# A change to a kernel

A Trainium2 kernel in raw Bass. Each change is traced through the code before it is run; then its result is given, and at the end why.

## The inputs

From the reference program:

~~~python
kernel_name = 'mk_conv_preact_d4_conv_nchw256_r4_baff97'
~~~

The reference program's inputs, by name, type and shape:

~~~text
x: float32 [32, 64, 28, 28]
L0_conv_fc1_w: float32 [16, 64]
L0_conv_fc2_w: float32 [256, 16]
L0_conv_fc2_b: float32 [256]
L0_conv_weight: float32 [4, 64, 64, 3, 3]
L1_conv_weight: float32 [64, 64, 3, 3]
L1_conv_w_scale: float32 [4]
L1_conv_ps_scale_p: float32 [4]
L1_conv_ps_scale_n: float32 [4]
L3_conv_w_proj: float32 [192, 64]
L3_conv_b_proj: float32 [192]
L3_conv_gn_w: float32 [64]
L3_conv_gn_b: float32 [64]
L3_conv_w_out: float32 [64, 64]
L3_conv_b_out: float32 [64]
~~~

## The kernel

This version passes the check below. Parts that the changes do not touch are left out, as marked.

~~~python
from contextlib import ExitStack
import numpy as np
import concourse.bass as bass
from concourse import mybir
B, C, H, W = 32, 64, 28, 28
T = H * W
NP = B // 2
HC = H // 2
CH = HC * W
BANK = 512
HID, KEXP = 16, 4
NG, GC = 4, 16
HP, WP = H + 2, W + 2
FLAT = HP * WP - 2
NH, DK = 4, 16
TT = 4 * W
NT = T // TT
NU = NT * NH
DEN_ROWS = 28
EPS = 1e-5
MAGIC = 1.5 * 2.0**23
QN, QP, QW = -128.0, 127.0, 3.0
F32, BF16, F16 = mybir.dt.float32, mybir.dt.bfloat16, mybir.dt.float16
ALU = mybir.AluOpType
ACT = mybir.ActivationFunctionType
AX = mybir.AxisListType
FIELDS = [
# ... lines 28 to 33 left out
AT = {}
# ... lines 35 to 38 left out
PARAMS = _at
# ... lines 40 to 42 left out
ROWS_HM, ROWS_L, ROWS_ALL = DK * 6, DK * 7, DK * 7 + 2
def build(nc, x_in, params, w0_in, w1_in, out):
    ctx = ExitStack()
    with ctx:
        def sb(name, shape, dt=F32):
            return ctx.enter_context(nc.sbuf_tensor(name, shape, dt))
        def sem(name):
            return ctx.enter_context(nc.semaphore(name))
        x = sb("x", [128, NP, T])
        par = sb("par", [128, PARAMS])
        def P(name, rows=128):
            return par[0:rows, AT[name][0]:AT[name][1]]
        bn = sb("bn", [128, 2, 6])
# ... lines 56 to 69 left out
        ARENA = 134 * 1024 // 4
        arena = sb("arena", [128, ARENA])
        cut = [0]
        def part(shape, dt=F32):
            n = int(np.prod(shape[1:])) * mybir.dt.size(dt) // 4
            a = arena[0:shape[0], cut[0]:cut[0] + n]
            cut[0] += n
            assert cut[0] <= ARENA, cut[0]
            if dt is not F32:
                a = a.bitcast(dt)
            names = " ".join("abcde"[:len(shape) - 1])
            if len(shape) > 2:
                a = a.rearrange(f"p ({names}) -> p {names}", **dict(zip("abcde", shape[1:])))
            return a
# ... lines 84 to 114 left out
        row_dct = [part([128, T]) for _ in range(2)]
        row_t = [part([TT, NT, 128]) for _ in range(2)]
        end2 = cut[0]
        cut[0] = 0
        qs = [part([128, NH, T], BF16) for _ in range(4)]
        ks = [part([128, NH, T], BF16) for _ in range(4)]
        vs = [part([TT, NT, NH, 2 * DK]) for _ in range(4)]
        probs = [[part([TT, T]) for _ in range(NH)] for _ in range(2)]
        xs = part([128, T])
        q32 = part([128, T])
        k32 = part([128, T])
        rest = part([128, T])
        q_parts = part([128, 3, T], BF16)
        k_parts = part([128, 3, T], BF16)
        mx = [part([TT, 2, NU]) for _ in range(2)]
        mx_all = part([TT, NU])
        neg32 = part([NU, TT])
        negm = part([NU, 2, TT], BF16)
        heads = [part([128, T]) for _ in range(2)]
        den_packed = part([NH * DEN_ROWS, T // DEN_ROWS])
        den_row = part([NH, T])
        den = part([128, T])
        q_bias = part([128, 1])
        half_b_out = part([128, 1])
        proj = part([128, T])
        gate = part([128, T])
        end3 = cut[0]
        ps = ctx.enter_context(nc.psum_tensor("ps", [128, 8, BANK], F32))
        def two(bank, cols=CH, rows=slice(0, 128)):
            return ps[rows, bank:bank + 2, 0:cols]
        def halves(a):
            return a.rearrange("p (c n) -> p c n", c=2)
        def xp(p):
            return x[:, bass.ds(p, 1), :].rearrange("p a t -> p (a t)")
        def col(a, p):
            return a[:, bass.ds(p, 1)]
        def lin(f, s0, i, per):
            return f(s0) if i is None else i * (f(s0 + per) - f(s0)) + f(s0)
# ... lines 153 to 190 left out
        s_taken = sem("s_taken")
        s_pv = sem("s_pv")
        s_acc = sem("s_acc")
        s_packed = sem("s_packed")
        s_recip = sem("s_recip")
        s_row = sem("s_row")
        s_den = sem("s_den")
        s_head = sem("s_head")
        s_m = sem("s_m")
        s_mf = sem("s_mf")
# ... lines 201 to 204 left out
        s_passed = {e: sem(f"s_passed_{e}".replace(".", "_"))
                    for e in (nc.sync.engine, nc.gpsimd.engine, nc.vector.engine)}
        s_init = sem("s_init")
        block = ctx.enter_context(nc.Block())
        AHEAD = 8
        def has_qk(s):
            return s % 2 == 1 and (s + 3) // 2 < NP
        def has_v(s):
            return s % 2 == 0 and (s + 2) // 2 < NP
        def has_out(s):
            return s % 2 == 0 and s >= 2
        def has_max(s, v):
            return s + 1 + (v + AHEAD) // NU < B
        U_Q, U_K, U_V, U_ACC, U_OUT = 2, 5, 5, 3, 18
        U_RECIP = 8, 16
        U_LAST = NU - AHEAD - 1
        U_MT = U_LAST + 1
        U_NEGM = U_MT + 2
        def ring(s):
            for u in range(NU):
                yield u
                if u == U_Q and has_qk(s):
                    yield "q"
                if u == U_K and has_qk(s):
                    yield "k"
                if u == U_V and has_v(s):
                    yield "v"
                if u == U_OUT and has_out(s):
                    yield "out"
                if u == U_MT and s + 1 < B:
                    yield "mt"
        FIRST = ["q", "k", "v", "mt", "q", "k"]
        def at_ring(s, what):
            return len(FIRST) + sum(len(list(ring(t))) for t in range(s)) + list(ring(s)).index(what)
        def max_units(s, u=0):
            return NU + AHEAD + NU * s + u
        def n_qk(s):
            return 2 + sum(has_qk(t) for t in range(s))
        def n_v(s):
            return 1 + sum(has_v(t) for t in range(s))
        def n_out(s):
            return sum(has_out(t) for t in range(s))
        STACK_DMAS = 6 * NH
        def n_pool(s):
            return 9 * n_qk(s) + 2 * n_out(s)
        STEP_LOOP = 4, B // 4 - 2, 4
        PAIR_LOOP = 4, NP // 2 - 3, 2
        def l3_steps(step, eng):
            for s in range(4):
                step(s, None)
            with eng.Fori(0, STEP_LOOP[1]) as i:
                for j in range(4):
                    step(4 + j, i)
            for s in range(B - 4, B):
                step(s, None)
        def pair_steps(step, eng):
            for p in range(4):
                step(p, None)
            with eng.Fori(0, PAIR_LOOP[1]) as i:
                for j in range(2):
                    step(4 + j, i)
            for p in (NP - 2, NP - 1):
                step(p, None)
        def at_pair(p, i):
            return p if i is None else 2 * i + p
        def wait_apart(eng, semaphore, value):
            eng.wait_ge(semaphore, value)
            if not isinstance(value, int):
                eng.sem_inc(s_passed[eng.engine], 1)
        @block.sync
        def _(sp):
# ... lines 276 to 286 left out
            def shift_step(p, i):
                wait_apart(sp, s_split, lin(lambda q: q + 1, p, i, 2))
                for im in range(2):
                    if p >= 1:
                        wait_apart(sp, s_psum1, lin(lambda q: 8 * (q - 1) + 4 * im + 4, p, i, 2))
                    for g in range(NG):
                        for k in range(2):
                            src = split1[im * C + g * GC:im * C + (g + 1) * GC, k, :]
                            over = bass.AP(src.tensor, src.offset, [list(src.ap)[0], [1, 3], [1, FLAT]])
                            sp.dma_start(shifted[im][k * 3 * GC:(k + 1) * 3 * GC, g, 0:FLAT],
                                         over).then_inc(s_shift[im], 16)
            pair_steps(shift_step, sp)
            def stack(im, s, i):
                to = (s + 3) % 4
                for h in range(NH):
                    r = im * C + h * DK
                    qp, kp = q_parts[r:r + DK, :, :], k_parts[r:r + DK, :, :]
                    for part in range(2):
                        rows = slice(part * 3 * DK, (part + 1) * 3 * DK)
                        sp.dma_start(qs[to][rows, h, :],
                                     qp[:, part:part + 1, :].to_broadcast([DK, 3, T])).then_inc(s_stack[im], 16)
                        sp.dma_start(ks[to][rows, h, :], kp[:, :, :]).then_inc(s_stack[im], 16)
                    sp.dma_start(qs[to][ROWS_HM:ROWS_L, h, :], qp[:, 2, :]).then_inc(s_stack[im], 16)
                    sp.dma_start(ks[to][ROWS_HM:ROWS_L, h, :], kp[:, 0, :]).then_inc(s_stack[im], 16)
            def minus_max(n, s, i):
                wait_apart(sp, s_negm, 1 if s < 0 else lin(lambda t: t + 2, s, i, 4))
                for k in range(2):
                    sp.dma_start(qs[n % 4][ROWS_L + k:ROWS_L + k + 1, :, :].rearrange("p h t -> p (h t)"),
                                 negm[:, k, :]).then_inc(s_mrow, 16)
# ... lines 316 to 322 left out
            def l3_dma(s, i):
                if s + 1 < B:
                    minus_max((s + 1) % 4, s, i)
                if has_qk(s):
                    wait_apart(sp, s_pool, lin(lambda t: n_pool(t) + 9, s, i, 4))
                    if s >= 1:
                        wait_apart(sp, s_s, lin(lambda t: NU * t, s, i, 4))
                    stack(0, s, i)
                if has_v(s):
                    if s >= 1:
                        wait_apart(sp, s_s, lin(lambda t: NU * t, s, i, 4))
                    stack(1, s, i)
                if s % 2 == 1 and s >= 3:
# ... lines 336 to 345 left out
        def _(pool):
            def low(p, i):
                pool.wait_ge(s_hi, lin(lambda q: q + 1, p, i, 2))
                nc.gpsimd.tensor_tensor(
                    split1[:, 1, :].rearrange("p (y x) -> p y x", y=HP)[:, 1:1 + H, 1:1 + W],
                    xn1[:, :].rearrange("p (y x) -> p y x", y=H),
                    split1[:, 0, :].rearrange("p (y x) -> p y x", y=HP)[:, 1:1 + H, 1:1 + W],
                    ALU.subtract).then_inc(s_split, 1)
            pair_steps(low, pool)
            def split(n, k0, dma_done, between=(lambda: None,) * 3):
                for k, (full, to) in enumerate(((q32, q_parts), (k32, k_parts))):
                    wait_apart(pool, s_taken, k0(k))
                    if k == 0 and dma_done is not None:
                        for im in range(2):
                            wait_apart(pool, s_stack[im], dma_done)
                    nc.gpsimd.tensor_copy(to[:, 0, :], full[:, :]).then_inc(s_pool, 1)
                    pool.wait_ge(s_pool, n(4 * k + 1))
                    nc.gpsimd.tensor_tensor(rest[:, :], full[:, :], to[:, 0, :], ALU.subtract).then_inc(s_pool, 1)
                    if k == 0:
                        between[0]()
                    wait_apart(pool, s_pool, n(4 * k + 2))
                    nc.gpsimd.tensor_copy(to[:, 1, :], rest[:, :]).then_inc(s_pool, 1)
                    pool.wait_ge(s_pool, n(4 * k + 3))
                    nc.gpsimd.tensor_tensor(to[:, 2, :], rest[:, :], to[:, 1, :], ALU.subtract).then_inc(s_pool, 1)
                    between[k + 1]()
                    wait_apart(pool, s_pool, n(4 * k + 4))
            def add_xs(p):
                nc.gpsimd.tensor_tensor(xp(p), xp(p), xs[:, :], ALU.add).then_inc(s_pool, 1)
            for p in range(2):
                pool.wait_ge(s_xs, p + 1)
                add_xs(p)
                pool.wait_ge(s_pool, 9 * p + 1)
                split(lambda k: 9 * p + 1 + k, lambda k: 4 * p + k + 1,
                      None if p == 0 else 16 * STACK_DMAS)
            def spread(img, n):
                wait_apart(pool, s_acc, n)
                pool.dma_start(den_packed[:, :], heads[img % 2][DK:128:2 * DK, :]).then_inc(s_packed, 16)
            def gather(n):
                wait_apart(pool, s_recip, n)
                pool.dma_start(den_row[:, :], den_packed[:, :]).then_inc(s_row, 16)
            def fan_out(n16, before):
                wait_apart(pool, s_row, n16)
                if not isinstance(before, int) or before > 0:
                    wait_apart(pool, s_head, before)
                src = den_row[:, :]
                (row, _), (step, cols) = list(src.ap)
                pool.dma_start(den[:, :], bass.AP(src.tensor, src.offset, [[row, NH], [0, 2 * DK], [step, cols]])
                               ).then_inc(s_den, 16)
            def divide(img, n16):
                a = heads[img % 2][:, :]
                pool.wait_ge(s_den, n16)
                nc.gpsimd.tensor_tensor(a, a, den[:, :], ALU.mult).then_inc(s_head, 1)
            def l3_pool(s, i):
                num = lin(lambda t: t, s, i, 4)
                num16 = lin(lambda t: 16 * t, s, i, 4)
                between = [lambda: spread(s - 1, num), lambda: gather(num), lambda: fan_out(num16, lin(lambda t: t - 1, s, i, 4))]
                if s == 0:
                    between = [lambda: None] * 3
                if has_qk(s):
                    p = (s + 3) // 2
                    wait_apart(pool, s_xs, lin(lambda t: n_qk(t) + 1, s, i, 4))
                    add_xs(p if i is None else 2 * i + p)
                    pool.wait_ge(s_pool, lin(lambda t: n_pool(t) + 1, s, i, 4))
                    split(lambda k: lin(lambda t: n_pool(t) + 1 + k, s, i, 4),
                          lambda k: lin(lambda t: at_ring(t, "qk"[k]) + 1, s, i, 4),
                          lin(lambda t: 16 * STACK_DMAS * ((t + 3) // 2), s, i, 4), between)
                else:
                    for f in between:
                        f()
                if s >= 1:
                    divide(s - 1, num16)
                if has_out(s):
                    out_step(lambda k: lin(lambda t: n_pool(t) + k, s, i, 4),
                             lin(lambda t: t // 2, s, i, 4),
                             s // 2 - 1 if i is None else 2 * i + s // 2 - 1)
            def out_step(n, k, p):
                wait_apart(pool, s_gate, k)
                nc.gpsimd.tensor_tensor(xp(p), xp(p), proj[:, :], ALU.add).then_inc(s_pool, 1)
                nc.gpsimd.tensor_tensor(gate[:, :], proj[:, :], gate[:, :], ALU.mult).then_inc(s_pool, 1)
                wait_apart(pool, s_pool, n(2))
                nc.gpsimd.tensor_tensor(xp(p), xp(p), gate[:, :], ALU.add).then_inc(s_done, 1)
            l3_steps(l3_pool, pool)
            spread(B - 1, B)
            gather(B)
            fan_out(16 * B, B - 1)
            divide(B - 1, 16 * B)
            out_step(lambda k: n_pool(B) + k, NP, NP - 1)
        @block.scalar
        def _(act):
            def roots(layer):
                act.wait_ge(s_var, layer + 1)
                nc.scalar.activation(root[:, :], tot[:, :], ACT.Sqrt).then_inc(s_root, 1)
            roots(0)
            act.wait_ge(s_l0v, 3)
            nc.scalar.activation(prob[:, :, :], logit[:, :, :], ACT.Exp).then_inc(s_l0s, 1)
            def l0(p, i):
                act.wait_ge(s_aggt, lin(lambda q: q + 1, p, i, 2))
                if p >= 2:
                    act.wait_ge(s_conv, lin(lambda q: 2 * (q - 1), p, i, 2))
                nc.scalar.activation(convw[p % 2][:, :, :].rearrange("p (b t) n -> p b (t n)", b=3),
                                     ps[:, 0:3, 0:3 * 128], ACT.Copy).then_inc(s_convw, 1)
            pair_steps(l0, act)
            roots(1)
            def l1(p, i):
                act.wait_ge(s_xn1, lin(lambda q: q + 1, p, i, 2))
                if p >= 1:
                    for n in range(2):
                        act.wait_ge(s_shift[n], lin(lambda q: 32 * NG * q, p, i, 2))
                nc.scalar.activation(
                    split1[:, 0, :].rearrange("p (y x) -> p y x", y=HP)[:, 1:1 + H, 1:1 + W],
                    xn1[:, :].rearrange("p (y x) -> p y x", y=H), ACT.Copy).then_inc(s_hi, 1)
                if p >= 1:
                    quantise(p - 1, i)
            def quantise(p, i):
                for u in range(2 * NG):
                    act.wait_ge(s_psum1, lin(lambda q: 8 * q + u + 1, p, i, 2))
                    if 8 * p + u >= 4:
                        act.wait_ge(s_quant, lin(lambda q: 8 * q + u - 3, p, i, 2))
                    nc.scalar.activation(halves(rounded[u % 4]), two(2 * (u % 2)), ACT.Identity,
                                         bias=magic[:, 0:1], scale=ratio[:, u % NG:u % NG + 1]
                                         ).then_inc(s_round, 1)
            act.wait_ge(s_w1q, 2)
            pair_steps(l1, act)
            quantise(NP - 1, None)
            roots(2)
            def l2(p, i):
                for k, to in ((0, x_t), (2, row_t)):
                    act.wait_ge(s_t2, lin(lambda q: 4 * q + k + 1, p, i, 2))
                    for b, (t0, t1) in enumerate(((0, 4), (4, NT))):
                        nc.scalar.activation(
                            to[p % 2][:, t0:t1, :].rearrange("p t n -> p (t n)"),
                            ps[0:TT, 4 * (k // 2) + b, 0:(t1 - t0) * 128], ACT.Copy).then_inc(s_e2, 1)
            pair_steps(l2, act)
            roots(3)
            roots(4)
            def take_q(n, place):
                act.wait_ge(s_s, n + 1)
                nc.scalar.activation(halves(q32), two(2 * place), ACT.Identity, bias=q_bias[:, 0:1],
                                     scale=DK**0.5).then_inc(s_taken, 1)
            def take_k(n, place):
                act.wait_ge(s_s, n + 1)
                nc.scalar.activation(halves(k32), two(2 * place), ACT.Identity, bias=P("bk"),
                                     scale=1.0).then_inc(s_taken, 1)
            def take_v(n, place, a, b):
                act.wait_ge(s_s, n + 1)
                for k, (t0, t1) in enumerate(((0, 4), (4, NT))):
                    src = ps[0:TT, 2 * place + k, 0:(t1 - t0) * 128].rearrange(
                        "p (t i h d) -> p i t h d", i=2, h=NH, d=DK)
                    for im, to in enumerate((a, b)):
                        last = nc.scalar.activation(to[:, t0:t1, :, 0:DK], src[:, im], ACT.Copy)
                last.then_inc(s_taken, 1)
            def take_mt(n, place, img):
                act.wait_ge(s_s, n + 1)
                if not isinstance(img, int) or img > 0:
                    act.wait_ge(s_negm, img)
                nc.scalar.activation(neg32[:, :], ps[0:NU, 2 * place, 0:TT], ACT.Copy,
                                     scale=-1.0).then_inc(s_taken, 1)
            def take_out(n, place):
                act.wait_ge(s_s, n + 1)
                nc.scalar.activation(halves(proj), two(2 * place), ACT.Identity, bias=half_b_out[:, 0:1],
                                     scale=0.5).then_inc(s_taken, 1)
                act.wait_ge(s_taken, n + 1)
                nc.scalar.activation(gate[:, :], proj[:, :], ACT.Tanh).then_inc(s_gate, 1)
            def take_heads(img, pv):
                act.wait_ge(s_pv, pv)
                nc.scalar.activation(halves(heads[img % 2]), two(4), ACT.Copy).then_inc(s_acc, 1)
            act.wait_ge(s_init, 4)
            take_q(0, 0)
            take_k(1, 1)
            take_v(2, 0, vs[0], vs[1])
            take_mt(3, 1, 0)
            act.wait_ge(s_pool, 9)
            take_q(4, 0)
            take_k(5, 1)
            def l3(s, i):
                for what in ring(s):
                    n = lin(lambda t: at_ring(t, what), s, i, 4)
                    place = at_ring(s, what) % 2
                    if what == "q":
                        act.wait_ge(s_pool, lin(n_pool, s, i, 4))
                        take_q(n, place)
                    elif what == "k":
                        take_k(n, place)
                    elif what == "v":
                        take_v(n, place, vs[(s + 2) % 4], vs[(s + 3) % 4])
                    elif what == "mt":
                        take_mt(n, place, lin(lambda t: t + 1, s, i, 4))
                    elif what == "out":
                        if s > 2:
                            act.wait_ge(s_done, lin(lambda t: t // 2 - 1, s, i, 4))
                        take_out(n, place)
                    else:
                        jt, h = divmod(what, NH)
                        act.wait_ge(s_s, n + 1)
                        if s >= 1 or jt >= 2:
                            act.wait_ge(s_pv, lin(lambda t: NT * t + jt - 1, s, i, 4))
                        nc.scalar.activation(halves(probs[(s + jt) % 2][h]), two(2 * place, rows=slice(0, TT)),
                                             ACT.Exp).then_inc(s_taken, 1)
                        if what == U_ACC and s >= 1:
                            take_heads(s - 1, lin(lambda t: NT * t, s, i, 4))
            l3_steps(l3, act)
            take_heads(B - 1, NT * B)
            act.wait_ge(s_done, NP - 1)
            n = at_ring(B - 1, NU - 1) + 1
            take_out(n, n % 2)
        @block.tensor
        def _(pe):
            def group_stats(layer, bank=7):
                pe.wait_ge(s_stat, 2 * layer + 1)
                nc.tensor.matmul(ps[:, bank, 0:NP], P("pair_mean"), chan[:, :],
                                 start=True, stop=True).then_inc(s_gmean, 1)
                pe.wait_ge(s_stat, 2 * layer + 2)
                nc.tensor.matmul(ps[:, bank, NP:2 * NP], P("pair_mean"), tot[:, :],
                                 start=True, stop=True).then_inc(s_gmean, 1)
            pe.wait_ge(s_par, 32)
            group_stats(0)
            pe.wait_ge(s_l0v, 1)
            nc.tensor.matmul(ps[0:2 * HID, 6, 0:NP], P("fc1"), pooled[:, :], start=True, stop=True).then_inc(s_l0t, 1)
            pe.wait_ge(s_l0v, 2)
            for k in range(KEXP):
# ... lines 566 to 569 left out
            def l0_transpose(p, i):
                pe.wait_ge(s_agg, lin(lambda q: q + 1, p, i, 2))
                if p >= 1:
                    pe.wait_ge(s_convw, lin(lambda q: q, p, i, 2))
                for t in range(9):
                    last = nc.tensor.transpose(ps[:, t // 3, (t % 3) * 128:(t % 3 + 1) * 128],
                                               aggd[:, t, :, :].rearrange("p a b -> p (a b)"), P("ident"))
                last.then_inc(s_aggt, 1)
# ... lines 578 to 597 left out
            def l1_conv(p, i):
                for im in range(2):
                    pe.wait_ge(s_shift[im], lin(lambda q: 32 * NG * (q + 1), p, i, 2))
                    for g in range(NG):
                        u = NG * im + g
# ... lines 603 to 626 left out
            def l1(p, i):
                l1_conv(p, i)
                if p >= 1:
                    l1_sum(p - 1, i)
# ... lines 631 to 664 left out
            pair_steps(l2, pe)
            group_stats(3)
            group_stats(4)
            for im in range(2):
                last = nc.tensor.matmul(ps[im * C:(im + 1) * C, 6, 0:1], P("w_out"), P("bv"), start=True, stop=True)
            last.then_inc(s_gmean, 1)
            def max_unit(img, v, m, between=lambda: None):
                h, it = divmod(v, NT)
                for c in range(2):
                    if not isinstance(m, int) or m > 0:
                        pe.wait_ge(s_mf, 2 * m + (c - 1))
                    nc.tensor.matmul(ps[0:TT, 6 + c, 0:CH], qs[img % 4][0:ROWS_L, h, it * TT:(it + 1) * TT],
                                     ks[img % 4][0:ROWS_L, h, c * CH:(c + 1) * CH], start=True, stop=True
                                     ).then_inc(s_m, 1)
                    if c == 0:
                        between()
            def max_t(place):
                nc.tensor.transpose(ps[0:NU, 2 * place, 0:TT], mx_all[:, :],
                                    P("ident", TT)[:, 0:TT]).then_inc(s_s, 1)
            def qk_product(name, place):
                for c in range(2):
                    last = nc.tensor.matmul(ps[:, 2 * place + c, 0:CH], P(name), xs[:, c * CH:(c + 1) * CH],
                                            start=True, stop=True)
                last.then_inc(s_s, 1)
            def v_product(place):
                for t in range(NT):
                    last = nc.tensor.matmul(ps[0:TT, 2 * place + t // 4, (t % 4) * 128:(t % 4 + 1) * 128],
                                            xs[:, t * TT:(t + 1) * TT], P("wv"), start=True, stop=True)
                last.then_inc(s_s, 1)
            def out_product(place):
                for c in range(2):
                    for im in range(2):
                        last = nc.tensor.matmul(ps[im * C:(im + 1) * C, 2 * place + c, 0:CH], P("w_out"),
                                                heads[im][:, c * CH:(c + 1) * CH], start=True, stop=True)
                last.then_inc(s_s, 1)
            def scores(s, u, place):
                jt, h = divmod(u, NH)
                for c in range(2):
                    last = nc.tensor.matmul(
                        ps[0:TT, 2 * place + c, 0:CH], ks[s % 4][0:ROWS_ALL, h, jt * TT:(jt + 1) * TT],
                        qs[s % 4][0:ROWS_ALL, h, c * CH:(c + 1) * CH], start=True, stop=True)
                last.then_inc(s_s, 1)
            def weigh(s, jt, c):
                for h in range(NH):
                    last = nc.tensor.matmul(ps[32 * h:32 * h + 32, 4 + c, 0:CH], vs[s % 4][:, jt, h, :],
                                            probs[(s + jt) % 2][h][:, c * CH:(c + 1) * CH],
                                            start=(jt == 0), stop=(jt == NT - 1),
                                            tile_position=(0, 32 * h))
                if c == 1:
                    last.then_inc(s_pv, 1)
            def free_place(n):
                pe.wait_ge(s_taken, n - 1)
            pe.wait_ge(s_xs, 1)
            qk_product("wq", 0)
            qk_product("wk", 1)
            free_place(2)
            v_product(0)
            pe.wait_ge(s_stack[0], 16 * STACK_DMAS)
            for v in range(NU):
                max_unit(0, v, v)
            free_place(3)
            pe.wait_ge(s_mx, 1)
            max_t(1)
            pe.wait_ge(s_xs, 2)
            for n, name in ((4, "wq"), (5, "wk")):
                free_place(n)
                qk_product(name, n % 2)
            pe.wait_ge(s_stack[1], 16 * STACK_DMAS)
            for v in range(AHEAD):
                max_unit(1, v, NU + v)
            def l3(s, i):
                def weigh_now(u):
                    jt, h = divmod(u, NH)
                    if h % 2 == 0 or (jt == 0 and s == 0):
                        return
                    if jt == 0:
                        weigh(s - 1, NT - 1, h // 2)
                    else:
                        if u == NH + 1 and s >= 1:
                            pe.wait_ge(s_acc, lin(lambda t: t, s, i, 4))
                        weigh(s, jt - 1, h // 2)
                for what in ring(s):
                    place = at_ring(s, what) % 2
                    if what == 0:
                        pe.wait_ge(s_mrow, lin(lambda t: 32 * (t + 1), s, i, 4))
                    if what == "q":
                        pe.wait_ge(s_xs, lin(lambda t: n_qk(t) + 1, s, i, 4))
                    if what == "out":
                        pe.wait_ge(s_head, lin(lambda t: t, s, i, 4))
                    if what == "mt":
                        pe.wait_ge(s_mx, lin(lambda t: t + 2, s, i, 4))
                    free_place(lin(lambda t: at_ring(t, what), s, i, 4))
                    if what in ("q", "k"):
                        qk_product("w" + what, place)
                    elif what == "v":
                        v_product(place)
                    elif what == "mt":
                        max_t(place)
                    elif what == "out":
                        out_product(place)
                    else:
                        scores(s, what, place)
                        if has_max(s, what):
                            img, v = s + 1 + (what + AHEAD) // NU, (what + AHEAD) % NU
                            if v == 0:
                                pe.wait_ge(s_stack[s % 2], lin(lambda t: 16 * STACK_DMAS * ((t + 2) // 2 + 1), s, i, 4))
                            max_unit(img, v, lin(lambda t: max_units(t, what), s, i, 4), lambda: weigh_now(what))
                        else:
                            weigh_now(what)
            l3_steps(l3, pe)
            n = at_ring(B - 1, NU - 1) + 1
            pe.wait_ge(s_taken, n)
            for c in range(2):
                weigh(B - 1, NT - 1, c)
            pe.wait_ge(s_head, B)
            out_product(n % 2)
        @block.vector
        def _(dve):
            v = nc.vector
            chain = [0, 0, None]
            def link(ins, apart=False):
                chain[0] += 1
                ins.then_inc(s_dve, 1)
                n = chain[0]
                n = n if chain[2] is None else chain[2] * chain[1] + n
                if apart:
                    wait_apart(dve, s_dve, n)
                else:
                    dve.wait_ge(s_dve, n)
            def stats(p):
                for c in range(2):
                    last = v.bn_stats(bn[:, c, :], halves(xp(p))[:, c, :])
                link(last, apart=True)
                link(v.bn_aggr(mv_pair[:, :], bn[:, :, :].rearrange("p a b -> p (a b)")))
                link(v.tensor_scalar(mv[:, bass.ds(p, 1), :].rearrange("p a b -> p (a b)"), mv_pair[:, :],
                                     1.0, None, ALU.mult))
# ... lines 801 to 815 left out
            def normalise(to, p, like=None):
                src = xp(p) if like is None else like(xp(p))
                return v.tensor_scalar(to, src, col(gmean, p), col(grstd, p), ALU.subtract, ALU.mult)
            def looped(step, eng_range, links):
                first, rounds, size = eng_range
                start, chain[1] = chain[0], links
                with dve.Fori(0, rounds) as i:
                    chain[2] = i
                    for j in range(size):
                        step(first + j, i)
                    assert chain[0] - start == links, chain[0] - start
                chain[0], chain[2] = start + links * rounds, None
# ... lines 828 to 839 left out
            dve.wait_ge(s_l0t, 1)
            v.tensor_scalar(hid[:, :], ps[0:2 * HID, 6, 0:NP], 0.0, None, ALU.max).then_inc(s_l0v, 1)
            dve.wait_ge(s_l0t, 2)
            for k in range(KEXP):
# ... lines 844 to 856 left out
                def weight(k):
                    return prob[:, bass.ds(pr, 1), k]
# ... lines 859 to 872 left out
            def pad(p, i):
                if p >= 2:
                    dve.wait_ge(s_conv, lin(lambda q: 2 * (q - 1), p, i, 2))
                normalise(pad0[p % 2][:, 1:1 + H, 1:1 + W], at_pair(p, i),
                          lambda a: a.rearrange("p (y x) -> p y x", y=H)).then_inc(s_pad, 1)
# ... lines 878 to 881 left out
            def l0(p, i):
                for c in range(2):
                    dve.wait_ge(s_conv, lin(lambda q: 2 * q + c + 1, p, i, 2))
                    xc = halves(xp(at_pair(p, i)))[:, c, :]
                    last = v.tensor_tensor(xc, xc, ps[:, 3 + 2 * (p % 2) + c, 0:CH], ALU.add)
                    last.then_inc(s_added, 1)
                wait_apart(dve, s_added, lin(lambda q: 2 * q + 2, p, i, 2))
                stats(at_pair(p, i))
                if p + 2 < NP:
                    mix(p + 2, i)
                    pad(p + 2, i)
# ... lines 893 to 921 left out
            def norm1(p, i):
                if p >= 1:
                    dve.wait_ge(s_split, lin(lambda q: q, p, i, 2))
                normalise(xn1[:, :], at_pair(p, i)).then_inc(s_xn1, 1)
            def l1(p, i):
                norm1(p, i)
                if p >= 1:
                    clip_sums(p - 1, i)
                if p >= 2:
                    add_sums(p - 2, i)
            def clip_sums(p, i):
                if p >= 2:
                    dve.wait_ge(s_sum, lin(lambda q: q - 1, p, i, 2))
                for u in range(2 * NG):
                    dve.wait_ge(s_round, lin(lambda q: 8 * q + u + 1, p, i, 2))
                    link(v.tensor_scalar(capped[:, :], rounded[u % 4][:, :], MAGIC, QP, ALU.subtract, ALU.min))
                    v.tensor_scalar(quant[2 * (p % 2) + u // NG][:, u % NG, :], capped[:, :], QN, None,
                                    ALU.max).then_inc(s_quant, 1)
                    dve.wait_ge(s_quant, lin(lambda q: 8 * q + u + 1, p, i, 2))
            def add_sums(p, i):
                pr = at_pair(p, i)
                dve.wait_ge(s_sum, lin(lambda q: q + 1, p, i, 2))
                v.tensor_tensor(halves(xp(pr)), halves(xp(pr)), two(4 + 2 * (p % 2)), ALU.add).then_inc(s_sumx, 1)
                wait_apart(dve, s_sumx, lin(lambda q: q + 1, p, i, 2))
                stats(pr)
# ... lines 947 to 955 left out
            def norm2(p, i):
                if p >= 2:
                    dve.wait_ge(s_t2, lin(lambda q: 4 * (q - 2) + 1, p, i, 2))
                normalise(xn2[p % 2][:, :], at_pair(p, i)).then_inc(s_xn2, 1)
# ... lines 960 to 995 left out
            for k in ks:
                v.memset(k[96:128, :, :], 1.0)
            for a in vs:
                last = v.memset(a[:, :, :, :], 1.0)
            last.then_inc(s_init, 1)
            dve.wait_ge(s_init, 4)
            def tokens(p):
                v.tensor_scalar(xs[:, :], xp(p), col(scale3, p), col(shift3, p), ALU.mult, ALU.add).then_inc(s_xs, 1)
            def take_max(img, u, m):
                for c in range(2):
                    dve.wait_ge(s_m, 2 * m + (c + 1))
                    v.tensor_reduce(mx[img % 2][:, c, u:u + 1], ps[0:TT, 6 + c, 0:CH], AX.X,
                                    ALU.max).then_inc(s_mf, 1)
            def join_max(img, m):
                wait_apart(dve, s_mf, 2 * m)
                v.tensor_tensor(mx_all[:, :], mx[img % 2][:, 0, :], mx[img % 2][:, 1, :], ALU.max).then_inc(s_mx, 1)
            def split_max(n):
                dve.wait_ge(s_taken, n)
                link(v.tensor_copy(negm[:, 0, :], neg32[:, :]))
                v.tensor_tensor(negm[:, 1, :], neg32[:, :], negm[:, 0, :], ALU.subtract).then_inc(s_negm, 1)
            def reciprocals(n16):
                dve.wait_ge(s_packed, n16)
                v.reciprocal(den_packed[:, :], den_packed[:, :]).then_inc(s_recip, 1)
            tokens(0)
            for u in range(NU):
                take_max(0, u, u)
                if u == 0:
                    dve.wait_ge(s_pool, 1)
                    dve.wait_ge(s_s, 3)
                    tokens(1)
            join_max(0, NU)
            for u in range(AHEAD):
                take_max(1, u, NU + u)
                if u == 0:
                    split_max(4)
            def l3(s, i):
                for u in range(NU):
                    if u == 0 and has_qk(s):
                        dve.wait_ge(s_pool, lin(lambda t: n_pool(t), s, i, 4))
                        dve.wait_ge(s_s, lin(lambda t: at_ring(t - 1, "v") + 1, s, i, 4))
                        p = (s + 3) // 2
                        tokens(p if i is None else 2 * i + p)
                    if has_max(s, u):
                        take_max(s + 1 + (u + AHEAD) // NU, (u + AHEAD) % NU,
                                 lin(lambda t: max_units(t, u), s, i, 4))
                    if u == U_LAST and s + 1 < B:
                        join_max(s + 1, lin(lambda t: max_units(t, u) + 1, s, i, 4))
                    if u == U_NEGM and s + 1 < B:
                        dve.wait_ge(s_mrow, lin(lambda t: 32 * (t + 1), s, i, 4))
                        split_max(lin(lambda t: at_ring(t, "mt") + 1, s, i, 4))
                    if u == U_RECIP[s % 2] and s >= 1:
                        reciprocals(lin(lambda t: 16 * t, s, i, 4))
# ... lines 1048 to 1054 left out
def pack(a):
    f = np.float32
    par = np.zeros((128, PARAMS), f)
    def put(name, value, rows=slice(0, 128)):
        par[rows, AT[name][0]:AT[name][1]] = value
    def diag2(m):
        z = np.zeros((2 * m.shape[0], 2 * m.shape[1]), f)
        z[:m.shape[0], :m.shape[1]] = m
        z[m.shape[0]:, m.shape[1]:] = m
        return z
    put("ident", np.eye(128, dtype=f))
    put("pair_mean", np.kron(np.eye(64, dtype=f), np.full((2, 2), 0.5, f)))
    put("fold", np.tile(np.eye(64, dtype=f), (2, 1)))
# ... lines 1068 to 1075 left out
    put("fc2_b", np.tile(a["L0_conv_fc2_b"].reshape(KEXP, C).T, (2, 1)))
# ... lines 1077 to 1085 left out
    put("bq", np.tile(b[:, 0].reshape(C), 2)[:, None])
    put("bk", np.tile(b[:, 1].reshape(C), 2)[:, None])
# ... lines 1088 to 1090 left out
    put("gn_w", np.tile(a["L3_conv_gn_w"], 2)[:, None])
    put("gn_b", np.tile(a["L3_conv_gn_b"], 2)[:, None])
# ... lines 1093 to 1095 left out
    put("b_out", np.tile(a["L3_conv_b_out"], 2)[:, None])
    w0 = a["L0_conv_weight"].transpose(1, 0, 2, 3, 4).reshape(C, W0_COLS)
    w0 = np.ascontiguousarray(np.tile(w0, (2, 1)))
# ... lines 1099 to 1101 left out
def kernel(**inputs):
# ... lines 1103 to 1108 left out
    args = [nc.dram_tensor(n, v.shape, mybir.dt.from_np(v.dtype), kind="ExternalInput").ap()
            for n, v in arrays.items()]
    args.append(nc.dram_tensor("out", (B, C, H, W), F32, kind="ExternalOutput").ap())
# ... lines 1112 to 1115 left out
~~~

## The check

Each version is built for the chip and then run in the instruction-level simulator with its race detector on. The run must end, and the outputs must be finite and agree with the reference within bounds. A version can fail by a data race, a semaphore race, a deadlock, NaN or inf, wrong values, a read of memory that it has not written, or a refusal by the build. The simulator fills memory that was never written with NaN and refuses most reads of bytes that still belong to an earlier tile.

## Change 1, to the kernel above

~~~diff
--- before.py
+++ after.py
@@ -16,6 +16,7 @@
 TT = 4 * W
 NT = T // TT
 NU = NT * NH
+NW = NU // 2
 DEN_ROWS = 28
 EPS = 1e-5
 MAGIC = 1.5 * 2.0**23
@@ -119,7 +120,7 @@
         qs = [part([128, NH, T], BF16) for _ in range(4)]
         ks = [part([128, NH, T], BF16) for _ in range(4)]
         vs = [part([TT, NT, NH, 2 * DK]) for _ in range(4)]
-        probs = [[part([TT, T]) for _ in range(NH)] for _ in range(2)]
+        probs = [part([TT, NH, CH]) for _ in range(2)]
         xs = part([128, T])
         q32 = part([128, T])
         k32 = part([128, T])
@@ -215,7 +216,7 @@
             return s % 2 == 0 and s >= 2
         def has_max(s, v):
             return s + 1 + (v + AHEAD) // NU < B
-        U_Q, U_K, U_V, U_ACC, U_OUT = 2, 5, 5, 3, 18
+        U_Q, U_K, U_V, U_OUT = 2, 5, 5, 18
         U_RECIP = 8, 16
         U_LAST = NU - AHEAD - 1
         U_MT = U_LAST + 1
@@ -236,6 +237,10 @@
         FIRST = ["q", "k", "v", "mt", "q", "k"]
         def at_ring(s, what):
             return len(FIRST) + sum(len(list(ring(t))) for t in range(s)) + list(ring(s)).index(what)
+        BANK_ACC, BANK_MAX, MAX_BANKS = 4, 5, 3
+        def weighed(u):
+            return (u - 3) // 2 if u % 2 else None
+        U_ACC0 = 2 * (NT - 1) + 3
         def max_units(s, u=0):
             return NU + AHEAD + NU * s + u
         def n_qk(s):
@@ -398,7 +403,7 @@
             def l3_pool(s, i):
                 num = lin(lambda t: t, s, i, 4)
                 num16 = lin(lambda t: 16 * t, s, i, 4)
-                between = [lambda: spread(s - 1, num), lambda: gather(num), lambda: fan_out(num16, lin(lambda t: t - 1, s, i, 4))]
+                between = [lambda: spread(s - 1, lin(lambda t: 2 * t, s, i, 4)), lambda: gather(num), lambda: fan_out(num16, lin(lambda t: t - 1, s, i, 4))]
                 if s == 0:
                     between = [lambda: None] * 3
                 if has_qk(s):
@@ -425,7 +430,7 @@
                 wait_apart(pool, s_pool, n(2))
                 nc.gpsimd.tensor_tensor(xp(p), xp(p), gate[:, :], ALU.add).then_inc(s_done, 1)
             l3_steps(l3_pool, pool)
-            spread(B - 1, B)
+            spread(B - 1, 2 * B)
             gather(B)
             fan_out(16 * B, B - 1)
             divide(B - 1, 16 * B)
@@ -506,9 +511,10 @@
                                      scale=0.5).then_inc(s_taken, 1)
                 act.wait_ge(s_taken, n + 1)
                 nc.scalar.activation(gate[:, :], proj[:, :], ACT.Tanh).then_inc(s_gate, 1)
-            def take_heads(img, pv):
+            def take_heads(img, c, pv):
                 act.wait_ge(s_pv, pv)
-                nc.scalar.activation(halves(heads[img % 2]), two(4), ACT.Copy).then_inc(s_acc, 1)
+                nc.scalar.activation(heads[img % 2][:, c * CH:(c + 1) * CH], ps[:, BANK_ACC, 0:CH],
+                                     ACT.Copy).then_inc(s_acc, 1)
             act.wait_ge(s_init, 4)
             take_q(0, 0)
             take_k(1, 1)
@@ -535,16 +541,18 @@
                             act.wait_ge(s_done, lin(lambda t: t // 2 - 1, s, i, 4))
                         take_out(n, place)
                     else:
-                        jt, h = divmod(what, NH)
+                        w, pair = divmod(what, 2)
                         act.wait_ge(s_s, n + 1)
-                        if s >= 1 or jt >= 2:
-                            act.wait_ge(s_pv, lin(lambda t: NT * t + jt - 1, s, i, 4))
-                        nc.scalar.activation(halves(probs[(s + jt) % 2][h]), two(2 * place, rows=slice(0, TT)),
-                                             ACT.Exp).then_inc(s_taken, 1)
-                        if what == U_ACC and s >= 1:
-                            take_heads(s - 1, lin(lambda t: NT * t, s, i, 4))
+                        if s >= 1 or w >= 2:
+                            act.wait_ge(s_pv, lin(lambda t: NW * t + w - 1, s, i, 4))
+                        nc.scalar.activation(probs[w % 2][:, 2 * pair:2 * pair + 2, :],
+                                             two(2 * place, rows=slice(0, TT)), ACT.Exp).then_inc(s_taken, 1)
+                        if what == 1 and s >= 1:
+                            take_heads(s - 1, 1, lin(lambda t: NW * t, s, i, 4))
+                        if what == U_ACC0:
+                            take_heads(s, 0, lin(lambda t: NW * t + NT, s, i, 4))
             l3_steps(l3, act)
-            take_heads(B - 1, NT * B)
+            take_heads(B - 1, 1, NW * B)
             act.wait_ge(s_done, NP - 1)
             n = at_ring(B - 1, NU - 1) + 1
             take_out(n, n % 2)
@@ -668,12 +676,16 @@
             for im in range(2):
                 last = nc.tensor.matmul(ps[im * C:(im + 1) * C, 6, 0:1], P("w_out"), P("bv"), start=True, stop=True)
             last.then_inc(s_gmean, 1)
-            def max_unit(img, v, m, between=lambda: None):
+            def max_unit(img, v, u, m, between=lambda: None, after_short=False):
                 h, it = divmod(v, NT)
                 for c in range(2):
-                    if not isinstance(m, int) or m > 0:
-                        pe.wait_ge(s_mf, 2 * m + (c - 1))
-                    nc.tensor.matmul(ps[0:TT, 6 + c, 0:CH], qs[img % 4][0:ROWS_L, h, it * TT:(it + 1) * TT],
+                    k = 2 * u + c
+                    if k >= MAX_BANKS:
+                        pe.wait_ge(s_mf, 2 * m + (c + 1 - MAX_BANKS))
+                    elif k < 2 and not (isinstance(m, int) and m == 0):
+                        pe.wait_ge(s_mf, 2 * m + (0 if after_short else c - 1))
+                    nc.tensor.matmul(ps[0:TT, BANK_MAX + k % MAX_BANKS, 0:CH],
+                                     qs[img % 4][0:ROWS_L, h, it * TT:(it + 1) * TT],
                                      ks[img % 4][0:ROWS_L, h, c * CH:(c + 1) * CH], start=True, stop=True
                                      ).then_inc(s_m, 1)
                     if c == 0:
@@ -698,20 +710,21 @@
                                                 heads[im][:, c * CH:(c + 1) * CH], start=True, stop=True)
                 last.then_inc(s_s, 1)
             def scores(s, u, place):
-                jt, h = divmod(u, NH)
-                for c in range(2):
+                w, pair = divmod(u, 2)
+                c, jt = divmod(w, NT)
+                for j in range(2):
+                    h = 2 * pair + j
                     last = nc.tensor.matmul(
-                        ps[0:TT, 2 * place + c, 0:CH], ks[s % 4][0:ROWS_ALL, h, jt * TT:(jt + 1) * TT],
+                        ps[0:TT, 2 * place + j, 0:CH], ks[s % 4][0:ROWS_ALL, h, jt * TT:(jt + 1) * TT],
                         qs[s % 4][0:ROWS_ALL, h, c * CH:(c + 1) * CH], start=True, stop=True)
                 last.then_inc(s_s, 1)
-            def weigh(s, jt, c):
+            def weigh(s, w):
+                jt = w % NT
                 for h in range(NH):
-                    last = nc.tensor.matmul(ps[32 * h:32 * h + 32, 4 + c, 0:CH], vs[s % 4][:, jt, h, :],
-                                            probs[(s + jt) % 2][h][:, c * CH:(c + 1) * CH],
-                                            start=(jt == 0), stop=(jt == NT - 1),
+                    last = nc.tensor.matmul(ps[32 * h:32 * h + 32, BANK_ACC, 0:CH], vs[s % 4][:, jt, h, :],
+                                            probs[w % 2][:, h, :], start=(jt == 0), stop=(jt == NT - 1),
                                             tile_position=(0, 32 * h))
-                if c == 1:
-                    last.then_inc(s_pv, 1)
+                last.then_inc(s_pv, 1)
             def free_place(n):
                 pe.wait_ge(s_taken, n - 1)
             pe.wait_ge(s_xs, 1)
@@ -721,7 +734,7 @@
             v_product(0)
             pe.wait_ge(s_stack[0], 16 * STACK_DMAS)
             for v in range(NU):
-                max_unit(0, v, v)
+                max_unit(0, v, v, v)
             free_place(3)
             pe.wait_ge(s_mx, 1)
             max_t(1)
@@ -731,18 +744,16 @@
                 qk_product(name, n % 2)
             pe.wait_ge(s_stack[1], 16 * STACK_DMAS)
             for v in range(AHEAD):
-                max_unit(1, v, NU + v)
+                max_unit(1, v, v, NU + v)
             def l3(s, i):
                 def weigh_now(u):
-                    jt, h = divmod(u, NH)
-                    if h % 2 == 0 or (jt == 0 and s == 0):
-                        return
-                    if jt == 0:
-                        weigh(s - 1, NT - 1, h // 2)
-                    else:
-                        if u == NH + 1 and s >= 1:
-                            pe.wait_ge(s_acc, lin(lambda t: t, s, i, 4))
-                        weigh(s, jt - 1, h // 2)
+                    w = weighed(u)
+                    if w == -1 and s >= 1:
+                        weigh(s - 1, NW - 1)
+                    elif w is not None and w >= 0:
+                        if w == 0 and s >= 1 or w == NT:
+                            pe.wait_ge(s_acc, lin(lambda t: 2 * t + w // NT, s, i, 4))
+                        weigh(s, w)
                 for what in ring(s):
                     place = at_ring(s, what) % 2
                     if what == 0:
@@ -768,14 +779,14 @@
                             img, v = s + 1 + (what + AHEAD) // NU, (what + AHEAD) % NU
                             if v == 0:
                                 pe.wait_ge(s_stack[s % 2], lin(lambda t: 16 * STACK_DMAS * ((t + 2) // 2 + 1), s, i, 4))
-                            max_unit(img, v, lin(lambda t: max_units(t, what), s, i, 4), lambda: weigh_now(what))
+                            max_unit(img, v, what, lin(lambda t: max_units(t, what), s, i, 4),
+                                     lambda: weigh_now(what), after_short=(s == 0))
                         else:
                             weigh_now(what)
             l3_steps(l3, pe)
             n = at_ring(B - 1, NU - 1) + 1
             pe.wait_ge(s_taken, n)
-            for c in range(2):
-                weigh(B - 1, NT - 1, c)
+            weigh(B - 1, NW - 1)
             pe.wait_ge(s_head, B)
             out_product(n % 2)
         @block.vector
@@ -1001,11 +1012,11 @@
             dve.wait_ge(s_init, 4)
             def tokens(p):
                 v.tensor_scalar(xs[:, :], xp(p), col(scale3, p), col(shift3, p), ALU.mult, ALU.add).then_inc(s_xs, 1)
-            def take_max(img, u, m):
+            def take_max(img, v, u, m):
                 for c in range(2):
                     dve.wait_ge(s_m, 2 * m + (c + 1))
-                    v.tensor_reduce(mx[img % 2][:, c, u:u + 1], ps[0:TT, 6 + c, 0:CH], AX.X,
-                                    ALU.max).then_inc(s_mf, 1)
+                    scores = ps[0:TT, BANK_MAX + (2 * u + c) % MAX_BANKS, 0:CH]
+                    nc.vector.tensor_reduce(mx[img % 2][:, c, v:v + 1], scores, AX.X, ALU.max).then_inc(s_mf, 1)
             def join_max(img, m):
                 wait_apart(dve, s_mf, 2 * m)
                 v.tensor_tensor(mx_all[:, :], mx[img % 2][:, 0, :], mx[img % 2][:, 1, :], ALU.max).then_inc(s_mx, 1)
@@ -1018,14 +1029,14 @@
                 v.reciprocal(den_packed[:, :], den_packed[:, :]).then_inc(s_recip, 1)
             tokens(0)
             for u in range(NU):
-                take_max(0, u, u)
+                take_max(0, u, u, u)
                 if u == 0:
                     dve.wait_ge(s_pool, 1)
                     dve.wait_ge(s_s, 3)
                     tokens(1)
             join_max(0, NU)
             for u in range(AHEAD):
-                take_max(1, u, NU + u)
+                take_max(1, u, u, NU + u)
                 if u == 0:
                     split_max(4)
             def l3(s, i):
@@ -1036,7 +1047,7 @@
                         p = (s + 3) // 2
                         tokens(p if i is None else 2 * i + p)
                     if has_max(s, u):
-                        take_max(s + 1 + (u + AHEAD) // NU, (u + AHEAD) % NU,
+                        take_max(s + 1 + (u + AHEAD) // NU, (u + AHEAD) % NU, u,
                                  lin(lambda t: max_units(t, u), s, i, 4))
                     if u == U_LAST and s + 1 < B:
                         join_max(s + 1, lin(lambda t: max_units(t, u) + 1, s, i, 4))
~~~

### Trace

1. The diff, hunk by hunk.
- `NW = NU // 2` is added: NU = 28, NW = 14.
- `probs` changes from 2x4 tiles [112, 784] to 2 tiles [112, 4, 392].
- `U_ACC` goes. `BANK_ACC, BANK_MAX, MAX_BANKS = 4, 5, 3`, `weighed` and `U_ACC0` = 15 arrive.
- `spread` waits on `s_acc` at 2t, and at 2B at the end.
- `take_heads` copies one half from bank 4. ACT's exp writes two heads of one column half, with new `s_pv` counts, and `take_heads` is called at units 1 and 15.
- `max_unit` and `take_max` rotate over banks 5, 6, 7 on `s_m` and `s_mf`.
- `scores`, `weigh` and `weigh_now` are reordered by w, the column half being w // 7.
- The callers in PE and DVE pass the extra unit index.

2. Space and shapes. The old `probs` took 8·784·4 = 25088 bytes per partition and the new one takes 2·4·392·4 = 12544, so it takes less of the arena. The exp output `probs[w % 2][:, 2 * pair:2 * pair + 2, :]` is [112, 2, 392], the shape of `two(2 * place, rows=slice(0, TT))`. `scores` puts head 2·pair+j in bank 2·place+j, which matches. Each output is 392 fp32, inside one bank.

3. Max banks inside a step. With k = 2u+c and global index g = 2m+c, `2 * m + (c + 1 - MAX_BANKS)` equals g-2, so reductions 0..g-3 are done. That frees the bank used three earlier. Middle trip u = 10, c = 0: k = 20, bank 7, last used by k = 17. Correct.

4. Max banks over a step boundary. A full step ends with k = 53, 54, 55 on banks 7, 5, 6. The next k = 0 (bank 5) waits g-1, covering k = 54. Next k = 1 (bank 6) waits g-1, covering k = 55. k = 2 has no wait, but bank 7's k = 53 is already covered. The AHEAD loop ends at k = 15 on bank 5. In step 0 `after_short` makes k = 0 wait for 2m, so every earlier reduction is done, and k = 14 on bank 7 is covered too. At s = 30 only u = 0..19 run, after a full step. DVE uses `(2 * u + c) % MAX_BANKS` with the same u. This rotation holds.

5. Can `weigh` read `probs` too early? `weighed` gives u = 1 → -1, 3 → 0, 15 → 6, 17 → 7, 27 → 12, and w = 13 runs at unit 1 of the next step. Weigh w needs exps 2w and 2w+1. At u = 2w+3, `free_place` waits `s_taken` n-1, entries through n-2, which include unit u-2 = 2w+1. Over the boundary, unit 27 is entry n-2 of unit 1. Closed by `pe.wait_ge(s_taken, n - 1)`.

6. Can exp overwrite `probs` too early? `NW * t + w - 1` proves weighs through w-2. At s = 1, w = 0 it is 13, so image 0's w = 12, the last user of `probs[0]`, is done. w = 1 waits 14, covering w = 13. Step 0 skips w < 2 only. Safe.

7. Bank 4. Image s's first half ends at weigh 6 (unit 15). ACT waits `NW * t + NT`, 14s+7, copies it, and PE at w = 7 (unit 17) waits `s_acc` 2s+1. The second half is copied at unit 1 of the next step after 14(s+1) weighs, and w = 0 at unit 3 waits 2(s+1). `spread` for image s-1 waits 2s, both halves. The counts agree. No cycle appears: weigh 6 is issued at PE unit 15 before any wait on its copy, and weigh 13 at unit 1 has no `s_acc` wait. In the last step ACT takes half 1 after 14·32 weighs.

8. Is `heads[img % 2]` free at the new time? Previously image s was copied in step s+1. Now `if what == U_ACC0:` runs `take_heads(s, 0, ...)` at unit 15 of step s. The reader is `out_product`, whose ring entry comes after `U_OUT` = 18 in even steps s >= 2. It reads `heads[0]` and `heads[1]`, images s-2 and s-1. At s = 2, ACT writes image 2's columns 0..391 into `heads[0]` at unit 15, while image 0 is still wanted there after unit 18.

9. Can PE read first? At unit 17 PE runs w = 7 and waits `s_acc` >= 2·2+1 = 5, the increment of that very copy. The "out" entry comes later, so the read is ordered after the overwrite. Half of image 0's result is replaced by undivided image 2 data. This repeats for every even s from 2 to 30. Finite wrong values follow if the run reaches the comparison.

10. Who else touches `heads[0]`? Pool's `divide(0)` reads and writes the whole tile at the end of pool step 1 and increments `s_head` to 1. Does anything carry that completion to ACT's unit 15 of step 2? ACT waits there on `s_s` and `s_pv`. ACT's `s_pool` wait belongs to "q", absent in even steps. The split's `s_pool` increments of step 1 precede `divide(0)`. PE's `pe.wait_ge(s_head, ...)` is at "out", after unit 18.

11. The indirect route is Pool's `spread(1)`, then `s_packed` 32, then DVE's reciprocal at unit 8, then later reductions, PE and ACT. `spread(1)` waits `s_acc` 4 only, not `s_head`, and is merely issued after `divide(0)`. The Trainium skill's GPSIMD reference says completion gates what waits on the instruction's semaphore and does not hold back the next Pool instruction. `fan_out` does wait `s_head` >= 1 before it overwrites `den`, but it follows `gather`, and its result reaches ACT only after unit 15. The new ACT write is therefore unordered with the divide's read and write of the same bytes.

12. Odd images are different. At s = 3, `heads[1]` held image 1, consumed by step 2's out product, which waited `s_head` >= 2. ACT took that product through `s_s` before moving on, so this write is ordered. The old timing gave image 2 the same cover, because its copy came in step 3. The second-half copy at unit 1 of the next step still has it.

13. Ranking. The bank rotation, probabilities and accumulator hold. The early half copy at unit 15 is the fault, with two effects. The missing order against Pool's `divide(s - 2)` is met first, at step 2. Corrupted input to `out_product` is certain on every schedule, but shows only when outputs are compared. A detector that judges by ordering should report the race before then. If it credits Pool's issue order through the `spread` DMA, the result would be wrong values instead. The forecast is a data race on `heads[0]`.

Verdict before the run: it fails with a data race (chance of passing: 3 in 100).

### Result

The version failed with a data race.

~~~text
RaceCondition: Single-core race (core 0)
WRITE(arena) without proper synchronization with prior op WRITE(arena) which is Pool instruction #52, but this WRITE is only synchronized with Pool instructions through #50.
Prior Instruction I-772 :  PL TensorTensor wait:S[s_den]>=16 out=[dt.float32@arena_set+25116:[[34304, 128], [1, 784]]] in=[dt.float32@arena_set+25116:[[34304, 128], [1, 784]], dt.float32@arena_set+27496:[[34304, 128], [1, 784]]] op=AluOpType.mult  update:S[s_head]++1
Current Instruction I-1803 : ACT Activation wait:S[s_pv]>=35 out=[dt.float32@arena_set+25116:[[34304, 128], [1, 392]]] in=[dt.float32@ps_set+2048:[[4096, 128], [1, 392]], 0, 1, 0] func=ActivationFunctionType.Copy  update:S[s_acc]++1
~~~

## Trying a fix

Steps 8 to 11 found this fault. Pool `I-772` is `divide(0)` (`s_den` >= 16), its completion carried by `s_head`. ACT `I-1803` waits `s_pv` >= 35 = 14·2+7, so it is `take_heads(2, 0, ...)` on `heads[0]`. The "out" entry must precede unit 15, giving both order and surviving input.

~~~diff
--- before.py
+++ after.py
@@ -217,5 +217,5 @@
         def has_max(s, v):
             return s + 1 + (v + AHEAD) // NU < B
-        U_Q, U_K, U_V, U_OUT = 2, 5, 5, 18
+        U_Q, U_K, U_V, U_OUT = 2, 5, 5, 14
         U_RECIP = 8, 16
         U_LAST = NU - AHEAD - 1
~~~

PE waits `s_head` >= s for "out" after unit 14, and ACT takes that product through `s_s` before the copy at unit 15. Both the divide and the matmul reads then precede it; odd steps inherit this. `at_ring` renumbers both engines alike, and the entry count is unchanged. The new risk is a cycle, but that `s_head` needs only ACT's unit 1 and DVE's unit 8. A fault hidden later remains possible. Chance of passing: 88 in 100.

The patched version passed the check.

The pass confirms that "out" after unit 14 orders the early copy behind `divide(s - 2)` and PE's reads; it does not test values on a chip, where the patched version was not run. The patch cures the fault and gives up four units of slack before PE waits for `s_head`. "must precede unit 15" holds only with two tiles: a larger `heads` is another place. "needs only" omits PE's weigh 13 and Pool's `spread`, `gather`, `fan_out` and `divide`.

## Why change 1 failed

The deciding rule is that a tile is not rewritten before its last reader and its last in-place writer are done. The rule comes from the code, the missing order from the message. In the passing kernel image 2 was copied in step 3, at `U_ACC` = 3, after ACT had taken step 2's product, whose `s_head` wait covered `divide(0)`.

A chip would be harmed (not run). PE's w = 7 waits for this copy's own increment before "out". If `divide(0)` ran first, the product therefore reads undivided image 2 data for that half of image 0. If `divide(0)` overlapped the copy or came after it, at least part of that half is still wrong, and image 2's data in it may be scaled by image 0's reciprocals.

The trace in hindsight. The forecast was right, and steps 8 to 11 decided it; they hold. The result settles the doubt left in step 13 about Pool's issue order through `spread(1)`: the checker covered ACT only through Pool #50, below the divide at #52. The overwriting copy of step 9 is the instruction that the message names, so the run stopped before the outputs were compared.

The patched version keeps two tiles and moves "out" ahead of the early copy, which removes both effects of step 13. It keeps the bank rotation and counts of steps 3 to 7, and nothing was reported against them there.

To carry over. When a change moves a producer's copy to an earlier step, recount how many buffers are live, and find the wait that carries the old tile's last reader and last in-place writer to the engine that now writes early.
